# A change to a kernel

A Trainium2 kernel in raw Bass. Each change is traced through the code before it is run; then its result is given, and at the end why.

## The inputs

From the reference program:

~~~python
kernel_name = 'mk_seq_preln_d1_jaxref_r4_8678d0'
_drawn_inputs = setup_inputs
def setup_inputs(seed: int=0):
    np.random.seed(seed)
    _w = jnp.asarray
    def _L0_attn_setup():
        import math
        import jax, jax.numpy as jnp
        import numpy as np
        N_HEADS = 8
        EPS = 1e-05
        key = jax.random.key(seed)
        ks = jax.random.split(key, 5)
        B, L, D = (4, 512, 256)
        w_scale = 0.02
        return {'x': jax.random.normal(ks[0], (B, L, D), dtype=jnp.float32), 'Wq': jax.random.normal(ks[1], (D, D), dtype=jnp.float32) * w_scale, 'Wk': jax.random.normal(ks[2], (D, D), dtype=jnp.float32) * w_scale, 'Wv': jax.random.normal(ks[3], (D, D), dtype=jnp.float32) * w_scale, 'Wo': jax.random.normal(ks[4], (D, D), dtype=jnp.float32) * w_scale, 'gn_weight': jnp.ones((D,), dtype=jnp.float32), 'gn_bias': jnp.zeros((D,), dtype=jnp.float32)}
    _L0_attn_in = _L0_attn_setup()
    def _L0_ffn_setup():
        import jax, jax.numpy as jnp
        import numpy as np
        MAX_VAL = 100.0
        key = jax.random.key(seed)
        k1, k2, k3 = jax.random.split(key, 3)
        B, S, D_IN, D_OUT = (4, 2048, 256, 256)
        x = jax.random.normal(k1, (B, S, D_IN), dtype=jnp.float32)
        weights = jax.random.normal(k2, (D_OUT, D_IN), dtype=jnp.float32)
        scale = jnp.ones((D_OUT,), dtype=jnp.float32)
        bias = jax.random.normal(k3, (D_OUT,), dtype=jnp.float32)
        return {'x': x, 'weights': weights, 'scale': scale, 'bias': bias}
    _L0_ffn_in = _L0_ffn_setup()
    _d = {'L0_attn_x': _L0_attn_in['x'], 'L0_attn_Wq': _L0_attn_in['Wq'], 'L0_attn_Wk': _L0_attn_in['Wk'], 'L0_attn_Wv': _L0_attn_in['Wv'], 'L0_attn_Wo': _L0_attn_in['Wo'], 'L0_attn_gn_weight': _L0_attn_in['gn_weight'], 'L0_attn_gn_bias': _L0_attn_in['gn_bias'], 'L0_ffn_weights': _L0_ffn_in['weights'], 'L0_ffn_scale': _L0_ffn_in['scale'], 'L0_ffn_bias': _L0_ffn_in['bias']}
    _x0 = _d['L0_attn_x']
    _d['L0_attn_x'] = jax.random.normal(jax.random.fold_in(jax.random.key(seed), 1), (8, 512, 256), dtype=_x0.dtype)
    del _x0
    return _d
def setup_inputs(seed=0):
    import zlib
    import numpy as np
    out = dict(_drawn_inputs(seed))
    spreads = {'L0_attn_gn_weight': (1.0, 0.2),
     'L0_attn_gn_bias': (0.0, 0.298),
     'L0_ffn_scale': (1.0, 0.2)}
    factors = {}
    for name, (base, spread) in spreads.items():
        noise = np.random.default_rng([zlib.crc32(name.encode()), seed]).standard_normal(out[name].shape)
        drawn = base * np.exp(spread * noise) if base else spread * noise
        out[name] = jnp.asarray(drawn.astype(out[name].dtype))
    for name, factor in factors.items():
        out[name] = (out[name] * factor).astype(out[name].dtype)
    return out
~~~

## The kernel

This version passes the check below. Parts that the changes do not touch are left out, as marked.

~~~python
from contextlib import ExitStack
import numpy as np
import concourse.bass as bass
from concourse import mybir
F32 = mybir.dt.float32
F16 = mybir.dt.float16
ALU = mybir.AluOpType
ACT = mybir.ActivationFunctionType
P = 128
B = 8
L = 512
D = 256
H = 8
DH = D // H
KC = D // P
HG = P // DH
NT = L // P
EPS = 1e-5
MAX_VAL = 100.0
class Seq:
    def __init__(self, offset, turn=None):
        self.offset, self.turn = offset, turn
        self.parity = offset % 2
    def __add__(self, k):
        return Seq(self.offset + k, self.turn)
    def count(self, each, more=0):
        fixed = self.offset * each + more
        return fixed if self.turn is None else self.turn * (2 * each) + fixed
    def same_parity_count(self, each, more=0):
        fixed = self.offset // 2 * each + more
        return fixed if self.turn is None else self.turn * each + fixed
    def is_(self, n):
        return self.turn is None and self.offset == n
def build(nc, x, wq_n, wk_n, wv_n, wo_t, ffn_t, columns, decay_q, decay_k, squares, out):
    x_v = x.rearrange("b (j p) c -> b p j c", p=P)
    out_v = out.rearrange("b (j p) c -> b p j c", p=P)
    halves = lambda w: w.rearrange("(k p) n -> p k n", p=P)
    with ExitStack() as ctx:
        def sb(name, shape, dt=F32):
            return ctx.enter_context(nc.sbuf_tensor(name, shape, dt))
        def sem(name):
            return ctx.enter_context(nc.semaphore(name))
# ... lines 43 to 65 left out
        dk = sb("dk", [P, KC, L])
        sq = sb("sq", [P, 4, P])
        ident, causal, same_head, head_avg = (sq[:, n, :] for n in range(4))
        neg_half = sb("neg_half", [P, NT])
        dve_gate, pool_gate = sb("dve_gate", [P, 1]), sb("pool_gate", [P, 1])
        xs = [sb(f"xs{p}", [P, NT, D]) for p in range(2)]
# ... lines 72 to 76 left out
        xn = sb("xn", [P, NT, D])
        xh = sb("xh", [P, KC, L], F16)
        xl = sb("xl", [P, KC, L], F16)
        qT = sb("qT", [P, KC, L])
        kT = sb("kT", [P, KC, L])
# ... lines 82 to 87 left out
        gm = sb("gm", [P, KC])
        gv = sb("gv", [P, KC])
        gmean = sb("gmean", [P, KC])
        ga = sb("ga", [P, KC])
        gdev = sb("gdev", [P, KC])
        gdev2 = sb("gdev2", [P, KC])
        gz = sb("gz", [P, KC])
        gve = sb("gve", [P, KC])
# ... lines 96 to 99 left out
        yn = sb("yn", [P, KC, L])
        yh = sb("yh", [P, KC, L], F16)
        yl = sb("yl", [P, KC, L], F16)
        x1 = [sb(f"x1_{p}", [P, NT, D]) for p in range(2)]
# ... lines 104 to 114 left out
        res = [sb(f"res{p}", [P, NT, D]) for p in range(2)]
        ps = ctx.enter_context(nc.psum_tensor("ps", [P, 8, 512], F32))
        Y, STATE, MISC = 4, 6, 7
        w_in, squares_in = sem("w_in"), sem("squares_in")
        x_in = [sem(f"x_in{p}") for p in range(2)]
        stored = [sem(f"stored{p}") for p in range(2)]
# ... lines 121 to 123 left out
        xnT_ps, q_ps, k_ps, v_ps = sem("xnT_ps"), sem("q_ps"), sem("k_ps"), sem("v_ps")
        gn_ps, wo_ps, ktok_ps = sem("gn_ps"), sem("wo_ps"), sem("ktok_ps")
# ... lines 126 to 130 left out
        q_sb, k_sb = sem("q_sb"), sem("k_sb")
        gn_st = sem("gn_st")
        x1_sb = sem("x1_sb")
        aggr2, ln2_st = sem("aggr2"), sem("ln2_st")
        masked = sem("masked")
        state_sb = sem("state_sb")
        xl_sb, yh_sb, yl_sb = sem("xl_sb"), sem("yh_sb"), sem("yl_sb")
        lo_sb, clip_sb = sem("lo_sb"), sem("clip_sb")
        xh_sb, v_sb, yn_sb, ktok_sb = sem("xh_sb"), sem("v_sb"), sem("yn_sb"), sem("ktok_sb")
        hi_sb, fT_sb = sem("hi_sb"), sem("fT_sb")
        const_ok, x_copied = sem("const_ok"), sem("x_copied")
        rs1_ok, xn_ok, grs_ok, rs2_ok, nb2_ok, xn2_ok, res_ok = (
            sem(n) for n in ("rs1_ok", "xn_ok", "grs_ok", "rs2_ok", "nb2_ok", "xn2_ok", "res_ok"))
        xn2b_ok = sem("xn2b_ok")
        UNITS = NT * KC
        GN_STEPS = 16
        UNIT = 1024.0
        FITS = 2.0 ** 14
        FREE = 1
        N_W = 5 * 16
        def steps(eng, step):
            step(Seq(0), True)
            with eng.Fori(0, (B - 2) // 2) as r:
                odd = Seq(1, r)
                step(odd, True)
                step(odd + 1, True)
            step(Seq(B - 1), True, last=True)
            step(Seq(B), False, last=True)
        block = ctx.enter_context(nc.Block())
        @block.sync
        def _(sp):
            def load_x(s):
                if not s.is_(1):
                    sp.wait_ge(xn_ok, (s + -1).count(1))
                    sp.wait_ge(x_copied, (s + -1).count(1))
                sp.dma_start(xs[s.parity][:, :, :], x_v[s.count(1)]).then_inc(x_in[s.parity], 16)
            sp.dma_start(xs[0][:, :, :], x_v[0]).then_inc(x_in[0], 16)
            rows = lambda w: w.rearrange("(g p) n -> p g n", p=P)
            sp.dma_start(wn[0][:, :, :], rows(wq_n)).then_inc(weight_in[0], 16)
            sp.dma_start(sq[:, :, :], squares.rearrange("n p m -> p n m")).then_inc(squares_in, 16)
            sp.dma_start(wn[1][:, :, :], rows(wk_n)).then_inc(weight_in[1], 16)
            sp.dma_start(wn[2][:, :, :], rows(wv_n)).then_inc(weight_in[2], 16)
            for sbuf, dram in ((dq, halves(decay_q)), (dk, halves(decay_k)), (cols, columns),
                               (wo, halves(wo_t)), (wf, halves(ffn_t))):
                sp.dma_start(sbuf[:, :, :], dram).then_inc(w_in, 16)
            sp.dma_start(xs[1][:, :, :], x_v[1]).then_inc(x_in[1], 16)
            def step(cur, has_cur, last=False):
                if cur.is_(0):
                    return
                if not last:
                    load_x(cur + 1)
            steps(sp, step)
            for p in range(2):
                sp.wait_ge(stored[p], 16 * (B // 2) + FREE)
        @block.tensor
        def _(pe):
            def xn_transposes(s, kc):
                if kc == 0:
                    pe.wait_ge(xn_ok, s.count(1, 1))
                for j in range(NT):
                    mm = pe.transpose(ps[:, MISC, j * P:(j + 1) * P], xn[:, j, kc * P:(kc + 1) * P], ident)
                mm.then_inc(xnT_ps, 1)
            PARTS = ((0, 0), (0, 1), (1, 0))
            def project_qk(s, m, bank, done, g):
                n = 0
                for pw, px in PARTS:
                    for kc in range(KC):
                        mm = pe.matmul(ps[:, bank + g, :], w16T[m][:, pw, kc, g * P:(g + 1) * P],
                                       (xh, xl)[px][:, kc, :], start=(n == 0), stop=(n == 3 * KC - 1))
                        n += 1
                mm.then_inc(done, 1)
            def project_v(s, half):
                bank = (MISC, STATE)[half]
                for j in range(2):
                    t, n = 2 * half + j, 0
                    for px, pw in PARTS:
                        for kc in range(KC):
                            mm = pe.matmul(ps[:, bank, j * D:(j + 1) * D], (xh, xl)[px][:, kc, t * P:(t + 1) * P],
                                           w16T[2][:, pw, kc, :], start=(n == 0), stop=(n == 3 * KC - 1))
                            n += 1
                mm.then_inc(v_ps, 1)
            def out_projection(s, half):
                for j in range(2):
                    t, n = 2 * half + j, 0
                    for py, pw in PARTS:
                        for kc in range(KC):
                            mm = pe.matmul(ps[:, Y + half, j * D:(j + 1) * D], (yh, yl)[py][:, kc, t * P:(t + 1) * P],
                                           wo16[:, pw, kc, :], start=(n == 0), stop=(n == 3 * KC - 1))
                            n += 1
                mm.then_inc(wo_ps, 1)
            def k_transposes(s, half):
                for j in range(2):
                    c = 2 * half + j
                    for g in range(KC):
                        mm = pe.transpose(ps[:, 2 + half, j * D + g * P:j * D + (g + 1) * P],
                                          kT[:, g, c * P:(c + 1) * P], ident)
                mm.then_inc(ktok_ps, 1)
            def scores(s, u):
                c, g = divmod(u, KC)
                for h in range(HG):
                    rows = slice(h * DH, (h + 1) * DH)
                    mm = pe.matmul(ps[:, h, 0:P], kT[rows, g, c * P:(c + 1) * P], qT[rows, g, c * P:(c + 1) * P],
                                   start=True, stop=True)
                mm.then_inc(scores_ps, 1)
            def update_state(s, c):
                if c == 0:
                    pe.wait_ge(v_sb, s.count(2, 2))
                    pe.wait_ge(ktok_sb, s.count(2, 1))
                else:
                    pe.wait_ge(state_sb, s.count(3, c))
                for g in range(KC):
                    mm = pe.matmul(ps[:, STATE, g * P:(g + 1) * P], ktok[:, c, g * P:(g + 1) * P],
                                   v[:, c, g * P:(g + 1) * P], start=(c == 0 and g == 0), stop=(c == NT - 2),
                                   skip_group_check=True)
                mm.then_inc(state_ps, 1)
            def outputs(s, u):
                c, g = divmod(u, KC)
                ys = ps[:, Y + g, c * P:(c + 1) * P]
                if c:
                    if g == 0:
                        pe.wait_ge(state_sb, s.count(3, c))
                    pe.matmul(ys, state[(c - 1) % 2][:, g, :], qT[:, g, c * P:(c + 1) * P],
                              start=True, stop=False, skip_group_check=True)
                for h in range(HG):
                    mm = pe.matmul(ps[h * DH:(h + 1) * DH, Y + g, c * P:(c + 1) * P],
                                   v[:, c, g * P + h * DH:g * P + (h + 1) * DH], probs[u % 2][:, h, :],
                                   start=(c == 0), stop=True, skip_group_check=True)
                if c == NT - 1:
                    mm.then_inc(y_ps, 1)
            def xn2_transposes(s, kc):
                if kc == 0:
                    pe.wait_ge(xn2_ok, s.count(1, 1 + FREE))
                    pe.wait_ge(xn2b_ok, s.count(1, 1))
                for j in range(NT):
                    mm = pe.transpose(ps[:, MISC, j * P:(j + 1) * P], xn2[:, j, kc * P:(kc + 1) * P], ident)
                mm.then_inc(xn2T_ps, 1)
            def ffn(s, o):
                n = 0
                for part in (hi, lo):
                    for kc in range(KC):
                        mm = pe.matmul(ps[:, MISC, :], wsign[:, kc, o * P:(o + 1) * P], part[:, kc, :],
                                       start=(n == 0), stop=(n == 2 * KC - 1))
                        n += 1
                mm.then_inc(ffn_ps, 1)
            def back_transposes(s, half):
                for j in range(2):
                    t = 2 * half + j
                    for o in range(KC):
                        mm = pe.transpose(ps[:, MISC, j * D + o * P:j * D + (o + 1) * P],
                                          fT[:, o, t * P:(t + 1) * P], ident)
                mm.then_inc(back_ps, 1)
            def misc(n, cur, has_cur, last):
                prev = cur + -1
                has_prev = not (cur.is_(0))
                if n is None:
                    return
                if n < 2 and not last:
                    nxt = cur + 1
                    if n == 0:
                        pe.wait_ge(v_sb, cur.count(2, 1))
                    else:
                        pe.wait_ge(xl_sb, nxt.count(2, 1))
                    xn_transposes(nxt, n)
                if not has_prev:
                    return
                if n == 2:
                    if not last:
                        pe.wait_ge(xl_sb, cur.count(2, 4))
                    elif has_cur:
                        pe.wait_ge(v_sb, cur.count(2, 1))
                    xn2_transposes(prev, 0)
                if n == 3:
                    pe.wait_ge(lo_sb, prev.count(2, 1))
                    xn2_transposes(prev, 1)
                if n == 4:
                    pe.wait_ge(lo_sb, prev.count(2, 2))
                    ffn(prev, 0)
                if n == 5:
                    pe.wait_ge(fT_sb, prev.count(2, 1))
                    ffn(prev, 1)
                if n == 6:
                    pe.wait_ge(fT_sb, prev.count(2, 2))
                    back_transposes(prev, 0)
                if n == 7:
                    pe.wait_ge(clip_sb, prev.count(2, 1 + FREE))
                    back_transposes(prev, 1)
            MISC_AT = (1, None, 2, 3, 4, 5, 6, 7)
            def step(cur, has_cur, last=False):
                has_prev = not cur.is_(0)
                prev = cur + -1
                if has_cur:
                    pe.wait_ge(xl_sb, cur.count(2, 2))
                    if has_prev:
                        pe.wait_ge(masked, cur.count(UNITS))
                    for g in range(KC):
                        project_qk(cur, 0, 0, q_ps, g)
                if has_prev:
                    pe.wait_ge(gn_st, prev.count(GN_STEPS, 6))
                    if not cur.is_(1):
                        pe.wait_ge(clip_sb, prev.count(2, FREE))
                    pe.matmul(ps[:, MISC, 0:KC], head_avg, gm[:, :], start=True, stop=True).then_inc(gn_ps, 1)
                if has_cur:
                    project_qk(cur, 1, 2, k_ps, 0)
                if has_prev:
                    pe.wait_ge(gn_st, prev.count(GN_STEPS, 10))
                    pe.matmul(ps[:, MISC, 0:KC], head_avg, gz[:, :], start=True, stop=True).then_inc(gn_ps, 1)
                if has_cur:
                    project_qk(cur, 1, 2, k_ps, 1)
                    if has_prev:
                        pe.wait_ge(gn_st, prev.count(GN_STEPS, 11))
                    project_v(cur, 0)
                    if has_prev:
                        pe.wait_ge(state_sb, cur.count(3))
                    project_v(cur, 1)
                if has_prev:
                    if cur.is_(1):
                        pe.wait_ge(wo_ok, 1)
                    pe.wait_ge(yl_sb, prev.count(2, 2))
                    for half in range(2):
                        out_projection(prev, half)
                if has_cur:
                    pe.wait_ge(k_sb, cur.count(2, 2))
                    for half in range(2):
                        k_transposes(cur, half)
                    misc(0, cur, has_cur, last)
                    update_state(cur, 0)
                    pe.wait_ge(q_sb, cur.count(2, 2))
                    pe.wait_ge(ktok_sb, cur.count(2, 2))
                    scores(cur, 0)
                    for u in range(UNITS):
                        c, g = divmod(u, KC)
                        pe.wait_ge(masked, cur.count(UNITS, u + 1))
                        if u + 1 < UNITS:
                            scores(cur, u + 1)
                        if has_prev and c == 0:
                            pe.wait_ge(x1_sb, prev.count(2, 1 + g))
                        outputs(cur, u)
                        if g == 0 and 0 < c < NT - 1:
                            update_state(cur, c)
                        misc(MISC_AT[u], cur, has_cur, last)
                else:
                    for n in range(2, 8):
                        misc(n, cur, has_cur, last)
            pe.wait_ge(squares_in, 16)
            for m in range(3):
                pe.wait_ge(w16_ok, m + 1)
                bank = ps[:, m, :].bitcast(F16).rearrange("p (h k d) -> p h k d", h=2, k=KC)
                for part in range(2):
                    for kc in range(KC):
                        for g in range(KC):
                            mm = pe.transpose(bank[:, part, kc, g * P:(g + 1) * P],
                                              w16[m][:, part, g, kc * P:(kc + 1) * P], ident16[:, :])
                mm.then_inc(wT_ps, 1)
                if m == 0:
                    xn_transposes(Seq(0), 0)
                    pe.wait_ge(xl_sb, 1)
                    xn_transposes(Seq(0), 1)
            pe.wait_ge(wT_sb, 3)
            steps(pe, step)
        @block.vector
        def _(dve):
            def ln_tile(j, src, st, aggr):
                dve.bn_stats(st[:, j, :], src[:, j, :]).then_inc(aggr, 1)
            def ln_sums(s, st, mv, nm, ve, aggr, done):
# ... lines 395 to 398 left out
                dve.wait_ge(aggr, s.count(2 * NT, 2 * NT))
                dve.tensor_scalar(ve[:, :], mv[:, :, 1], EPS, None, ALU.add).then_inc(done, 1)
                dve.tensor_scalar(nm[:, :], mv[:, :, 0], -1.0, None, ALU.mult).then_inc(done, 1)
            def ln1_tiles(s, tiles):
                if 0 in tiles:
                    dve.wait_ge(x_in[s.parity], s.same_parity_count(16, 16))
                    if not s.is_(0):
                        dve.wait_ge(xn_ok, s.count(1))
                for j in tiles:
                    ln_tile(j, xs[s.parity], st1, aggr1)
            def ln1_sums(s):
                ln_sums(s, st1, mv1, nm1, ve1, aggr1, ln1_st)
            def ln2_tile(s, j):
                dve.wait_ge(x1_sb, s.count(2, 1 + j // 2))
                if j == 0 and not s.is_(0):
                    dve.wait_ge(xn2_ok, s.count(1, FREE))
                    dve.wait_ge(xn2T_ps, s.count(2, FREE))
                ln_tile(j, x1[s.parity], st2, aggr2)
            def ln2_sums(s):
                ln_sums(s, st2, mv2, nm2, ve2, aggr2, ln2_st)
            def decayed(s, g, bank, seen, table, dst, done):
                dve.wait_ge(seen, s.count(2, g + 1))
                dve.tensor_tensor(dst[:, g, :], ps[:, bank + g, :], table[:, g, :], ALU.mult).then_inc(done, 1)
            def gn_row(s, g):
                dve.wait_ge(y_ps, s.count(2, g + 1))
                dve.bn_stats(gst[:, g, :], ps[:, Y + g, :]).then_inc(gn_st, 1)
            def gn_rows(s):
                dve.wait_ge(gn_st, s.count(GN_STEPS, 2))
                dve.memset(dve_gate[:, :], 0.0)
                for g in range(KC):
                    dve.bn_aggr(gmv[:, g, :], gst[:, g, :]).then_inc(gn_st, 1)
                dve.wait_ge(gn_st, s.count(GN_STEPS, 4))
                dve.tensor_tensor(gm[:, :], gmv[:, :, 0], unscale[:, 2, :], ALU.mult).then_inc(gn_st, 1)
                dve.tensor_tensor(gv[:, :], gmv[:, :, 1], unscale_v2[:, :], ALU.mult).then_inc(gn_st, 1)
            def gn_deviation(s):
                dve.wait_ge(gn_ps, s.count(2, 1))
                dve.tensor_tensor(gdev[:, :], ps[:, MISC, 0:KC], gm[:, :], ALU.subtract).then_inc(gn_st, 1)
                dve.tensor_copy(gmean[:, :], ps[:, MISC, 0:KC]).then_inc(gn_st, 1)
                dve.wait_ge(gn_st, s.count(GN_STEPS, 8))
                dve.tensor_tensor(gdev2[:, :], gdev[:, :], gdev[:, :], ALU.mult).then_inc(gn_st, 1)
                dve.wait_ge(gn_st, s.count(GN_STEPS, 9))
                dve.tensor_tensor(gz[:, :], gdev2[:, :], gv[:, :], ALU.add).then_inc(gn_st, 1)
            def gn_variance(s):
                dve.wait_ge(gn_ps, s.count(2, 2))
                dve.tensor_scalar(gve[:, :], ps[:, MISC, 0:KC], EPS, None, ALU.add).then_inc(gn_st, 1)
            def gn_affine(s):
                dve.wait_ge(grs_ok, s.count(1, 1))
                dve.tensor_tensor(ga[:, :], grs[:, :], gn_cols[:, 0, :], ALU.mult).then_inc(gn_st, 1)
                dve.wait_ge(gn_st, s.count(GN_STEPS, 12))
                dve.tensor_tensor(gscale[:, :], ga[:, :], unscale[:, 2, :], ALU.mult).then_inc(gn_st, 1)
                dve.tensor_tensor(gms[:, :], gmean[:, :], ga[:, :], ALU.mult).then_inc(gn_st, 1)
                dve.wait_ge(gn_st, s.count(GN_STEPS, 14))
                dve.tensor_tensor(gbias[:, :], gn_cols[:, 1, :], gms[:, :], ALU.subtract).then_inc(gn_st, 2)
            def split_yn(s):
                for g in range(KC):
                    dve.wait_ge(yn_sb, s.count(2, g + 1))
                    dve.tensor_copy(yh[:, g, :], yn[:, g, :]).then_inc(yh_sb, 1)
                for g in range(KC):
                    dve.wait_ge(yh_sb, s.count(2, g + 1))
                    dve.tensor_tensor(yl[:, g, :], yn[:, g, :], yh[:, g, :], ALU.subtract).then_inc(yl_sb, 1)
            def residual(s, half):
                dve.wait_ge(wo_ps, s.count(2, half + 1))
                if half == 0:
                    dve.wait_ge(x_copied, s.count(1, 1))
                j = slice(2 * half, 2 * half + 2)
                dve.scalar_tensor_tensor(x1[s.parity][:, j, :], ps[:, Y + half, :].rearrange("p (j c) -> p j c", j=2),
                                         out_scale[:, :], x1[s.parity][:, j, :], ALU.mult, ALU.add).then_inc(x1_sb, 1)
            def mask(s, u):
                dve.wait_ge(scores_ps, s.count(UNITS, u + 1))
                dve.tensor_tensor(probs[u % 2][:, :, :], ps[:, 0:HG, 0:P],
                                  causal.rearrange("p (a t) -> p a t", a=1).broadcast_to([P, HG, P]),
                                  ALU.mult).then_inc(masked, 1)
            def copy_state(s, c):
                dve.wait_ge(state_ps, s.count(3, c + 1))
                dve.tensor_tensor(state[c % 2][:, :, :], ps[:, STATE, 0:KC * P].rearrange("p (g n) -> p g n", g=KC),
                                  same_head.rearrange("p (a t) -> p a t", a=1).broadcast_to([P, KC, P]),
                                  ALU.mult).then_inc(state_sb, 1)
            def xn_low(s, kc):
                dve.wait_ge(xh_sb, s.count(2, kc + 1))
                dve.tensor_tensor(xl[:, kc, :], ps[:, MISC, :], xh[:, kc, :], ALU.subtract).then_inc(xl_sb, 1)
            def low_part(s, kc):
                dve.wait_ge(hi_sb, s.count(2, kc + 1))
                dve.tensor_tensor(lo[:, kc, :], ps[:, MISC, :], hi[:, kc, :], ALU.subtract).then_inc(lo_sb, 1)
            def clip(s, half):
                dve.wait_ge(back_ps, s.count(2, half + 1))
                if half == 0 and not (s.is_(0)):
                    dve.wait_ge(res_ok, s.count(1, FREE))
                dve.tensor_scalar(clipped[:, 2 * half:2 * half + 2, :],
                                  ps[:, MISC, :].rearrange("p (j c) -> p j c", j=2),
                                  MAX_VAL, -MAX_VAL, ALU.min, ALU.max).then_inc(clip_sb, 1)
            def step(cur, has_cur, last=False):
                has_prev = not (cur.is_(0))
                prev = cur + -1
                if has_prev:
                    gn_rows(prev)
                if has_cur:
                    decayed(cur, 0, 0, q_ps, dq, qT, q_sb)
                if not last:
                    ln1_tiles(cur + 1, (0, 1))
                if has_prev:
                    gn_deviation(prev)
                if has_cur:
                    decayed(cur, 1, 0, q_ps, dq, qT, q_sb)
                if has_prev:
                    gn_variance(prev)
                if not last:
                    ln1_tiles(cur + 1, (2, 3))
                if has_prev:
                    gn_affine(prev)
                if not last:
                    ln1_sums(cur + 1)
                if has_cur:
                    for g in range(KC):
                        decayed(cur, g, 2, k_ps, dk, kT, k_sb)
                if has_prev:
                    split_yn(prev)
                    for half in range(2):
                        residual(prev, half)
                        for j in range(2):
                            ln2_tile(prev, 2 * half + j)
                    ln2_sums(prev)
                if not has_cur:
                    low_part(prev, 0)
                    low_part(prev, 1)
                    clip(prev, 0)
                    clip(prev, 1)
                    return
                for u in range(UNITS):
                    mask(cur, u)
                    if u in (0, 3, 5):
                        copy_state(cur, u // 2)
                    if u in (0, 2) and not last:
                        xn_low(cur + 1, u // 2)
                    if u in (3, 4) and has_prev:
                        low_part(prev, u - 3)
                    if u == 7:
                        gn_row(cur, 0)
                        if has_prev:
                            clip(prev, 0)
                            clip(prev, 1)
                        gn_row(cur, 1)
            ln1_tiles(Seq(0), range(NT))
            ln1_sums(Seq(0))
            chain = [0]
            def after(ins):
                chain[0] += 1
                ins.then_inc(set_up, 1)
                dve.wait_ge(set_up, chain[0])
            dve.wait_ge(squares_in, 16)
            after(dve.tensor_copy(ident16[:, :], ident))
            for m in range(3):
# ... lines 550 to 559 left out
                dve.tensor_tensor(w16[m][:, 1, :, :], wscaled[m][:, :, :], w16[m][:, 0, :, :],
                                  ALU.subtract).then_inc(w16_ok, 1)
                if m == 0:
                    xn_low(Seq(0), 0)
# ... lines 564 to 586 left out
            after(dve.tensor_scalar(wpos[:, :, :], wf[:, :, :], 0.0, 2.0, ALU.is_ge, ALU.mult))
            dve.tensor_scalar(wsign[:, :, :], wpos[:, :, :], -1.0, None, ALU.add).then_inc(wo_ok, 1)
            steps(dve, step)
        @block.scalar
        def _(act):
            def copy_xh(s, kc):
                act.wait_ge(xnT_ps, s.count(2, kc + 1))
                act.copy(xh[:, kc, :], ps[:, MISC, :]).then_inc(xh_sb, 1)
            def step(cur, has_cur, last=False):
                has_prev = not (cur.is_(0))
                prev = cur + -1
                if has_cur:
                    act.wait_ge(x_in[cur.parity], cur.same_parity_count(16, 16))
                    act.copy(x1[cur.parity][:, :, :], xs[cur.parity][:, :, :]).then_inc(x_copied, 1)
                if has_prev:
                    act.wait_ge(gn_st, prev.count(GN_STEPS, GN_STEPS))
                    for g in range(KC):
                        act.activation(yn[:, g, :], ps[:, Y + g, :], ACT.Identity, bias=gbias[:, g:g + 1],
                                       scale=gscale[:, g:g + 1]).then_inc(yn_sb, 1)
                if has_cur:
                    for half in range(2):
                        act.wait_ge(v_ps, cur.count(2, half + 1))
                        act.copy(v[:, 2 * half:2 * half + 2, :],
                                 ps[:, (MISC, STATE)[half], :].rearrange("p (j c) -> p j c", j=2)).then_inc(v_sb, 1)
                    for half in range(2):
                        act.wait_ge(ktok_ps, cur.count(2, half + 1))
                        act.copy(ktok[:, 2 * half:2 * half + 2, :],
                                 ps[:, 2 + half, :].rearrange("p (j c) -> p j c", j=2)).then_inc(ktok_sb, 1)
                if not last:
                    for kc in range(KC):
                        copy_xh(cur + 1, kc)
                if has_prev:
                    act.wait_ge(nb2_ok, prev.count(1, 1))
                    if not prev.is_(0):
                        act.wait_ge(xn2T_ps, prev.count(2, FREE))
                    for j in range(NT // 2, NT):
                        ins = act.activation(xn2[:, j, :], x1[prev.parity][:, j, :], ACT.Identity,
                                             bias=nb2[:, j:j + 1], scale=rs2[:, j:j + 1])
                    ins.then_inc(xn2b_ok, 1)
                    for kc in range(KC):
                        act.wait_ge(xn2T_ps, prev.count(2, kc + 1 + FREE))
                        act.copy(hi[:, kc, :], ps[:, MISC, :]).then_inc(hi_sb, 1)
                    for o in range(KC):
                        act.wait_ge(ffn_ps, prev.count(2, o + 1))
                        act.activation(fT[:, o, :], ps[:, MISC, :], ACT.Identity, bias=cols[:, 3, o:o + 1],
                                       scale=cols[:, 2, o:o + 1]).then_inc(fT_sb, 1)
                    act.wait_ge(res_ok, prev.count(1, 1 + FREE))
                    act.dma_start(out_v[prev.count(1)], res[prev.parity][:, :, :]).then_inc(stored[prev.parity], 16)
            for m in range(3):
                act.wait_ge(wT_ps, m + 1)
                act.copy(w16T[m][:, :, :, :].rearrange("p h k d -> p (h k d)"),
                         ps[:, m, :].bitcast(F16)).then_inc(wT_sb, 1)
                if m == 0:
                    for kc in range(KC):
                        copy_xh(Seq(0), kc)
            act.wait_ge(w_in, N_W)
            steps(act, step)
        @block.gpsimd
# ... lines 645 to 671 left out
            def step(cur, has_cur, last=False):
                has_prev = not (cur.is_(0))
                prev = cur + -1
                if has_prev:
                    pool.wait_ge(gn_st, prev.count(GN_STEPS, 11))
                    pool.tensor_tensor(grs[:, :], gve[:, :], neg_half[:, 0:KC], ALU.pow).then_inc(grs_ok, 1)
                if not last:
                    norm1(cur + 1)
                if has_prev:
                    norm2(prev)
                    pool.wait_ge(clip_sb, prev.count(2, 2 + FREE))
                    if not prev.is_(0):
                        pool.wait_ge(stored[prev.parity], prev.same_parity_count(16, FREE))
                    pool.tensor_tensor(res[prev.parity][:, :, :], clipped[:, :, :], x1[prev.parity][:, :, :],
                                       ALU.add).then_inc(res_ok, 1)
# ... lines 687 to 702 left out
def by_partition(vectors):
    return np.stack(vectors).reshape(len(vectors), KC, P).transpose(2, 0, 1)
def kernel(**inputs):
# ... lines 706 to 720 left out
    aps = [nc.dram_tensor(k, v.shape, _mybir.dt.from_np(v.dtype), kind="ExternalInput").ap() for k, v in given.items()]
    res = nc.dram_tensor("res_out", given["x"].shape, _mybir.dt.from_np(given["x"].dtype), kind="ExternalOutput").ap()
# ... lines 723 to 726 left out
~~~

## The check

Each version is built for the chip and then run in the instruction-level simulator with its race detector on. The run must end, and the outputs must be finite and agree with the reference within bounds. A version can fail by a data race, a semaphore race, a deadlock, NaN or inf, wrong values, a read of memory that it has not written, or a refusal by the build. The simulator fills memory that was never written with NaN and refuses most reads of bytes that still belong to an earlier tile. The race detector takes semaphore waits and drains, with what follows from them, as order. Queue order serves between TensorE's matmuls and transposes, except in the row-tile case below; on another engine it does not order a compute instruction's write after an earlier compute instruction's read, whatever the distance. It also counts as data races, when nothing orders them, two engines on one PSUM bank and 32-partition quadrant, reads included; two matmuls from different row tiles of one tiling mode into one bank and quadrant; and two Pool instructions in which different Q7 cores both read or both write the same 16 partitions, the cores being counted from each operand's start partition. A wait on an engine's compute instruction covers its earlier compute instructions. Most reads of SBUF or PSUM bytes last written under another tensor's name are refused, padding included.

## Change 1, to the kernel above

~~~diff
--- before.py
+++ after.py
@@ -179,6 +179,9 @@
                     return
                 if not last:
                     load_x(cur + 1)
+                prev = cur + -1
+                sp.wait_ge(res_ok, prev.count(1, 1 + FREE))
+                sp.dma_start(out_v[prev.count(1)], res[prev.parity][:, :, :]).then_inc(stored[prev.parity], 16)
             steps(sp, step)
             for p in range(2):
                 sp.wait_ge(stored[p], 16 * (B // 2) + FREE)
@@ -187,17 +190,20 @@
             def xn_transposes(s, kc):
                 if kc == 0:
                     pe.wait_ge(xn_ok, s.count(1, 1))
+                else:
+                    pe.wait_ge(xl_sb, s.count(2, 1))
                 for j in range(NT):
-                    mm = pe.transpose(ps[:, MISC, j * P:(j + 1) * P], xn[:, j, kc * P:(kc + 1) * P], ident)
+                    mm = pe.transpose(ps[:, STATE, j * P:(j + 1) * P], xn[:, j, kc * P:(kc + 1) * P], ident)
                 mm.then_inc(xnT_ps, 1)
             PARTS = ((0, 0), (0, 1), (1, 0))
             def project_qk(s, m, bank, done, g):
-                n = 0
-                for pw, px in PARTS:
-                    for kc in range(KC):
+                for kc in range(KC):
+                    if m == 0 and g == 0:
+                        pe.wait_ge(xl_sb, s.count(2, kc + 1))
+                    for n, (pw, px) in enumerate(PARTS):
                         mm = pe.matmul(ps[:, bank + g, :], w16T[m][:, pw, kc, g * P:(g + 1) * P],
-                                       (xh, xl)[px][:, kc, :], start=(n == 0), stop=(n == 3 * KC - 1))
-                        n += 1
+                                       (xh, xl)[px][:, kc, :], start=(kc == 0 and n == 0),
+                                       stop=(kc == KC - 1 and n == len(PARTS) - 1))
                 mm.then_inc(done, 1)
             def project_v(s, half):
                 bank = (MISC, STATE)[half]
@@ -279,98 +285,83 @@
                         mm = pe.transpose(ps[:, MISC, j * D + o * P:j * D + (o + 1) * P],
                                           fT[:, o, t * P:(t + 1) * P], ident)
                 mm.then_inc(back_ps, 1)
-            def misc(n, cur, has_cur, last):
-                prev = cur + -1
-                has_prev = not (cur.is_(0))
-                if n is None:
-                    return
-                if n < 2 and not last:
-                    nxt = cur + 1
-                    if n == 0:
-                        pe.wait_ge(v_sb, cur.count(2, 1))
-                    else:
-                        pe.wait_ge(xl_sb, nxt.count(2, 1))
-                    xn_transposes(nxt, n)
-                if not has_prev:
-                    return
-                if n == 2:
-                    if not last:
-                        pe.wait_ge(xl_sb, cur.count(2, 4))
-                    elif has_cur:
-                        pe.wait_ge(v_sb, cur.count(2, 1))
-                    xn2_transposes(prev, 0)
-                if n == 3:
-                    pe.wait_ge(lo_sb, prev.count(2, 1))
-                    xn2_transposes(prev, 1)
-                if n == 4:
-                    pe.wait_ge(lo_sb, prev.count(2, 2))
-                    ffn(prev, 0)
-                if n == 5:
-                    pe.wait_ge(fT_sb, prev.count(2, 1))
-                    ffn(prev, 1)
-                if n == 6:
-                    pe.wait_ge(fT_sb, prev.count(2, 2))
-                    back_transposes(prev, 0)
-                if n == 7:
-                    pe.wait_ge(clip_sb, prev.count(2, 1 + FREE))
-                    back_transposes(prev, 1)
-            MISC_AT = (1, None, 2, 3, 4, 5, 6, 7)
+            def second_half(s, n):
+                if n == 0:
+                    xn2_transposes(s, 0)
+                elif n == 1:
+                    pe.wait_ge(lo_sb, s.count(2, 1))
+                    xn2_transposes(s, 1)
+                elif n == 2:
+                    pe.wait_ge(lo_sb, s.count(2, 2))
+                    ffn(s, 0)
+                elif n == 3:
+                    pe.wait_ge(fT_sb, s.count(2, 1))
+                    ffn(s, 1)
+                elif n == 4:
+                    pe.wait_ge(fT_sb, s.count(2, 2))
+                    back_transposes(s, 0)
+                elif n == 5:
+                    pe.wait_ge(clip_sb, s.count(2, 1 + FREE))
+                    back_transposes(s, 1)
             def step(cur, has_cur, last=False):
                 has_prev = not cur.is_(0)
                 prev = cur + -1
                 if has_cur:
-                    pe.wait_ge(xl_sb, cur.count(2, 2))
-                    if has_prev:
-                        pe.wait_ge(masked, cur.count(UNITS))
-                    for g in range(KC):
-                        project_qk(cur, 0, 0, q_ps, g)
+                    project_qk(cur, 0, 0, q_ps, 1)
                 if has_prev:
                     pe.wait_ge(gn_st, prev.count(GN_STEPS, 6))
-                    if not cur.is_(1):
+                    pe.matmul(ps[:, STATE, 0:KC], head_avg, gm[:, :], start=True, stop=True).then_inc(gn_ps, 1)
+                if has_cur:
+                    project_qk(cur, 1, 2, k_ps, 0)
+                if has_prev:
+                    pe.wait_ge(gn_st, prev.count(GN_STEPS, 10))
+                    pe.matmul(ps[:, STATE, 0:KC], head_avg, gz[:, :], start=True, stop=True).then_inc(gn_ps, 1)
+                if has_cur:
+                    project_qk(cur, 1, 2, k_ps, 1)
+                    if has_prev and not cur.is_(1):
                         pe.wait_ge(clip_sb, prev.count(2, FREE))
-                    pe.matmul(ps[:, MISC, 0:KC], head_avg, gm[:, :], start=True, stop=True).then_inc(gn_ps, 1)
-                if has_cur:
-                    project_qk(cur, 1, 2, k_ps, 0)
-                if has_prev:
-                    pe.wait_ge(gn_st, prev.count(GN_STEPS, 10))
-                    pe.matmul(ps[:, MISC, 0:KC], head_avg, gz[:, :], start=True, stop=True).then_inc(gn_ps, 1)
-                if has_cur:
-                    project_qk(cur, 1, 2, k_ps, 1)
+                    project_v(cur, 0)
                     if has_prev:
                         pe.wait_ge(gn_st, prev.count(GN_STEPS, 11))
-                    project_v(cur, 0)
-                    if has_prev:
-                        pe.wait_ge(state_sb, cur.count(3))
                     project_v(cur, 1)
+                    pe.wait_ge(k_sb, cur.count(2, 2))
+                    for half in range(2):
+                        k_transposes(cur, half)
                 if has_prev:
                     if cur.is_(1):
                         pe.wait_ge(wo_ok, 1)
                     pe.wait_ge(yl_sb, prev.count(2, 2))
-                    for half in range(2):
-                        out_projection(prev, half)
-                if has_cur:
-                    pe.wait_ge(k_sb, cur.count(2, 2))
-                    for half in range(2):
-                        k_transposes(cur, half)
-                    misc(0, cur, has_cur, last)
-                    update_state(cur, 0)
+                    out_projection(prev, 0)
+                if has_cur:
                     pe.wait_ge(q_sb, cur.count(2, 2))
                     pe.wait_ge(ktok_sb, cur.count(2, 2))
                     scores(cur, 0)
-                    for u in range(UNITS):
-                        c, g = divmod(u, KC)
-                        pe.wait_ge(masked, cur.count(UNITS, u + 1))
-                        if u + 1 < UNITS:
-                            scores(cur, u + 1)
-                        if has_prev and c == 0:
-                            pe.wait_ge(x1_sb, prev.count(2, 1 + g))
-                        outputs(cur, u)
-                        if g == 0 and 0 < c < NT - 1:
-                            update_state(cur, c)
-                        misc(MISC_AT[u], cur, has_cur, last)
-                else:
-                    for n in range(2, 8):
-                        misc(n, cur, has_cur, last)
+                if has_prev:
+                    out_projection(prev, 1)
+                if not has_cur:
+                    pe.wait_ge(clip_sb, prev.count(2, FREE))
+                    for n in range(6):
+                        second_half(prev, n)
+                    return
+                update_state(cur, 0)
+                for u in range(UNITS):
+                    c, g = divmod(u, KC)
+                    pe.wait_ge(masked, cur.count(UNITS, u + 1))
+                    if u + 1 < UNITS:
+                        scores(cur, u + 1)
+                    if has_prev and c == 0:
+                        pe.wait_ge(x1_sb, prev.count(2, 1 + g))
+                    outputs(cur, u)
+                    if g == 0 and 0 < c < NT - 1:
+                        update_state(cur, c)
+                    if u == 7 and not last:
+                        project_qk(cur + 1, 0, 0, q_ps, 0)
+                    if u >= 2 and has_prev:
+                        second_half(prev, u - 2)
+                    if u in (5, 6) and not last:
+                        if u == 5:
+                            pe.wait_ge(state_sb, cur.count(3, 3))
+                        xn_transposes(cur + 1, u - 5)
             pe.wait_ge(squares_in, 16)
             for m in range(3):
                 pe.wait_ge(w16_ok, m + 1)
@@ -382,10 +373,10 @@
                                               w16[m][:, part, g, kc * P:(kc + 1) * P], ident16[:, :])
                 mm.then_inc(wT_ps, 1)
                 if m == 0:
-                    xn_transposes(Seq(0), 0)
-                    pe.wait_ge(xl_sb, 1)
-                    xn_transposes(Seq(0), 1)
+                    for kc in range(KC):
+                        xn_transposes(Seq(0), kc)
             pe.wait_ge(wT_sb, 3)
+            project_qk(Seq(0), 0, 0, q_ps, 0)
             steps(pe, step)
         @block.vector
         def _(dve):
@@ -432,15 +423,15 @@
                 dve.tensor_tensor(gv[:, :], gmv[:, :, 1], unscale_v2[:, :], ALU.mult).then_inc(gn_st, 1)
             def gn_deviation(s):
                 dve.wait_ge(gn_ps, s.count(2, 1))
-                dve.tensor_tensor(gdev[:, :], ps[:, MISC, 0:KC], gm[:, :], ALU.subtract).then_inc(gn_st, 1)
-                dve.tensor_copy(gmean[:, :], ps[:, MISC, 0:KC]).then_inc(gn_st, 1)
+                dve.tensor_tensor(gdev[:, :], ps[:, STATE, 0:KC], gm[:, :], ALU.subtract).then_inc(gn_st, 1)
+                dve.tensor_copy(gmean[:, :], ps[:, STATE, 0:KC]).then_inc(gn_st, 1)
                 dve.wait_ge(gn_st, s.count(GN_STEPS, 8))
                 dve.tensor_tensor(gdev2[:, :], gdev[:, :], gdev[:, :], ALU.mult).then_inc(gn_st, 1)
                 dve.wait_ge(gn_st, s.count(GN_STEPS, 9))
                 dve.tensor_tensor(gz[:, :], gdev2[:, :], gv[:, :], ALU.add).then_inc(gn_st, 1)
             def gn_variance(s):
                 dve.wait_ge(gn_ps, s.count(2, 2))
-                dve.tensor_scalar(gve[:, :], ps[:, MISC, 0:KC], EPS, None, ALU.add).then_inc(gn_st, 1)
+                dve.tensor_scalar(gve[:, :], ps[:, STATE, 0:KC], EPS, None, ALU.add).then_inc(gn_st, 1)
             def gn_affine(s):
                 dve.wait_ge(grs_ok, s.count(1, 1))
                 dve.tensor_tensor(ga[:, :], grs[:, :], gn_cols[:, 0, :], ALU.mult).then_inc(gn_st, 1)
@@ -449,13 +440,11 @@
                 dve.tensor_tensor(gms[:, :], gmean[:, :], ga[:, :], ALU.mult).then_inc(gn_st, 1)
                 dve.wait_ge(gn_st, s.count(GN_STEPS, 14))
                 dve.tensor_tensor(gbias[:, :], gn_cols[:, 1, :], gms[:, :], ALU.subtract).then_inc(gn_st, 2)
-            def split_yn(s):
-                for g in range(KC):
-                    dve.wait_ge(yn_sb, s.count(2, g + 1))
-                    dve.tensor_copy(yh[:, g, :], yn[:, g, :]).then_inc(yh_sb, 1)
-                for g in range(KC):
-                    dve.wait_ge(yh_sb, s.count(2, g + 1))
-                    dve.tensor_tensor(yl[:, g, :], yn[:, g, :], yh[:, g, :], ALU.subtract).then_inc(yl_sb, 1)
+            def split_yn(s, g):
+                dve.wait_ge(yn_sb, s.count(2, g + 1))
+                dve.tensor_copy(yh[:, g, :], yn[:, g, :]).then_inc(yh_sb, 1)
+                dve.wait_ge(yh_sb, s.count(2, g + 1))
+                dve.tensor_tensor(yl[:, g, :], yn[:, g, :], yh[:, g, :], ALU.subtract).then_inc(yl_sb, 1)
             def residual(s, half):
                 dve.wait_ge(wo_ps, s.count(2, half + 1))
                 if half == 0:
@@ -475,7 +464,7 @@
                                   ALU.mult).then_inc(state_sb, 1)
             def xn_low(s, kc):
                 dve.wait_ge(xh_sb, s.count(2, kc + 1))
-                dve.tensor_tensor(xl[:, kc, :], ps[:, MISC, :], xh[:, kc, :], ALU.subtract).then_inc(xl_sb, 1)
+                dve.tensor_tensor(xl[:, kc, :], ps[:, STATE, :], xh[:, kc, :], ALU.subtract).then_inc(xl_sb, 1)
             def low_part(s, kc):
                 dve.wait_ge(hi_sb, s.count(2, kc + 1))
                 dve.tensor_tensor(lo[:, kc, :], ps[:, MISC, :], hi[:, kc, :], ALU.subtract).then_inc(lo_sb, 1)
@@ -491,33 +480,29 @@
                 prev = cur + -1
                 if has_prev:
                     gn_rows(prev)
+                    gn_deviation(prev)
                 if has_cur:
                     decayed(cur, 0, 0, q_ps, dq, qT, q_sb)
-                if not last:
-                    ln1_tiles(cur + 1, (0, 1))
-                if has_prev:
-                    gn_deviation(prev)
+                if has_prev:
+                    gn_variance(prev)
                 if has_cur:
                     decayed(cur, 1, 0, q_ps, dq, qT, q_sb)
-                if has_prev:
-                    gn_variance(prev)
-                if not last:
-                    ln1_tiles(cur + 1, (2, 3))
+                    decayed(cur, 0, 2, k_ps, dk, kT, k_sb)
                 if has_prev:
                     gn_affine(prev)
-                if not last:
-                    ln1_sums(cur + 1)
-                if has_cur:
-                    for g in range(KC):
-                        decayed(cur, g, 2, k_ps, dk, kT, k_sb)
-                if has_prev:
-                    split_yn(prev)
-                    for half in range(2):
-                        residual(prev, half)
-                        for j in range(2):
-                            ln2_tile(prev, 2 * half + j)
+                if has_cur:
+                    decayed(cur, 1, 2, k_ps, dk, kT, k_sb)
+                if has_prev:
+                    split_yn(prev, 0)
+                    split_yn(prev, 1)
+                    residual(prev, 0)
+                    ln2_tile(prev, 0)
+                if not has_cur:
+                    ln2_tile(prev, 1)
+                    residual(prev, 1)
+                    ln2_tile(prev, 2)
+                    ln2_tile(prev, 3)
                     ln2_sums(prev)
-                if not has_cur:
                     low_part(prev, 0)
                     low_part(prev, 1)
                     clip(prev, 0)
@@ -527,16 +512,29 @@
                     mask(cur, u)
                     if u in (0, 3, 5):
                         copy_state(cur, u // 2)
-                    if u in (0, 2) and not last:
-                        xn_low(cur + 1, u // 2)
-                    if u in (3, 4) and has_prev:
-                        low_part(prev, u - 3)
+                    if has_prev:
+                        if u == 0:
+                            ln2_tile(prev, 1)
+                            residual(prev, 1)
+                            ln2_tile(prev, 2)
+                            ln2_tile(prev, 3)
+                            ln2_sums(prev)
+                        if u in (3, 4):
+                            low_part(prev, u - 3)
+                        if u == 7:
+                            clip(prev, 0)
+                    if not last:
+                        if u in (1, 2):
+                            ln1_tiles(cur + 1, (2 * u - 2, 2 * u - 1))
+                            if u == 2:
+                                ln1_sums(cur + 1)
+                        if u in (6, 7):
+                            xn_low(cur + 1, u - 6)
                     if u == 7:
                         gn_row(cur, 0)
+                        gn_row(cur, 1)
                         if has_prev:
-                            clip(prev, 0)
                             clip(prev, 1)
-                        gn_row(cur, 1)
             ln1_tiles(Seq(0), range(NT))
             ln1_sums(Seq(0))
             chain = [0]
@@ -591,18 +589,20 @@
         def _(act):
             def copy_xh(s, kc):
                 act.wait_ge(xnT_ps, s.count(2, kc + 1))
-                act.copy(xh[:, kc, :], ps[:, MISC, :]).then_inc(xh_sb, 1)
+                act.copy(xh[:, kc, :], ps[:, STATE, :]).then_inc(xh_sb, 1)
             def step(cur, has_cur, last=False):
                 has_prev = not (cur.is_(0))
                 prev = cur + -1
-                if has_cur:
-                    act.wait_ge(x_in[cur.parity], cur.same_parity_count(16, 16))
-                    act.copy(x1[cur.parity][:, :, :], xs[cur.parity][:, :, :]).then_inc(x_copied, 1)
                 if has_prev:
                     act.wait_ge(gn_st, prev.count(GN_STEPS, GN_STEPS))
                     for g in range(KC):
                         act.activation(yn[:, g, :], ps[:, Y + g, :], ACT.Identity, bias=gbias[:, g:g + 1],
                                        scale=gscale[:, g:g + 1]).then_inc(yn_sb, 1)
+                if has_cur:
+                    act.wait_ge(x_in[cur.parity], cur.same_parity_count(16, 16))
+                    if has_prev:
+                        act.wait_ge(res_ok, prev.count(1, FREE))
+                    act.copy(x1[cur.parity][:, :, :], xs[cur.parity][:, :, :]).then_inc(x_copied, 1)
                 if has_cur:
                     for half in range(2):
                         act.wait_ge(v_ps, cur.count(2, half + 1))
@@ -612,9 +612,6 @@
                         act.wait_ge(ktok_ps, cur.count(2, half + 1))
                         act.copy(ktok[:, 2 * half:2 * half + 2, :],
                                  ps[:, 2 + half, :].rearrange("p (j c) -> p j c", j=2)).then_inc(ktok_sb, 1)
-                if not last:
-                    for kc in range(KC):
-                        copy_xh(cur + 1, kc)
                 if has_prev:
                     act.wait_ge(nb2_ok, prev.count(1, 1))
                     if not prev.is_(0):
@@ -626,12 +623,13 @@
                     for kc in range(KC):
                         act.wait_ge(xn2T_ps, prev.count(2, kc + 1 + FREE))
                         act.copy(hi[:, kc, :], ps[:, MISC, :]).then_inc(hi_sb, 1)
-                    for o in range(KC):
+                for o in range(KC):
+                    if has_prev:
                         act.wait_ge(ffn_ps, prev.count(2, o + 1))
                         act.activation(fT[:, o, :], ps[:, MISC, :], ACT.Identity, bias=cols[:, 3, o:o + 1],
                                        scale=cols[:, 2, o:o + 1]).then_inc(fT_sb, 1)
-                    act.wait_ge(res_ok, prev.count(1, 1 + FREE))
-                    act.dma_start(out_v[prev.count(1)], res[prev.parity][:, :, :]).then_inc(stored[prev.parity], 16)
+                    if not last:
+                        copy_xh(cur + 1, o)
             for m in range(3):
                 act.wait_ge(wT_ps, m + 1)
                 act.copy(w16T[m][:, :, :, :].rearrange("p h k d -> p (h k d)"),
~~~

### Trace

1. Inventory, in diff order.
- SP: the output store moves here, waiting `res_ok`; it touches `res`, `stored`.
- PE `xn_transposes`: bank 7 (MISC) becomes bank 6 (STATE), with an `xl_sb` wait inside for kc=1.
- `project_qk`: kc becomes the outer loop, with `xl_sb` waits per kc for m=0, g=0.
- `misc` becomes `second_half`, n=0..5, on bank 7.
- PE `step`: the gn matmuls use bank 6; q group 0 of the next sequence is issued at u=7; v, k transposes, output projection and scores are reordered; xn transposes come at u=5,6.
- PE setup: q group 0 of sequence 0 is issued ahead of the steps.
- DVE: gn and `xn_low` read bank 6; `split_yn` is per g; ln1, ln2, residual, clip and gn rows are reordered.
- ACT: `copy_xh` reads bank 6 and alternates with `fT`; the `x1` copy follows yn behind a `res_ok` wait; the store is removed.

2. Can SP block its own loads? At cur=1, `load_x(2)` waits for `xn_ok` and `x_copied` at 1, both about sequence 0. Then `res_ok` >= 0+1+FREE is awaited and output 0 stored. At cur=4, x5 is loaded before the wait for res(3). ln1 of sequence 5 runs in DVE step 4 and needs only that load. Step 3's SP wait was for res(2), produced in step 3, so no cycle forms. At cur=7 output 6 is stored, at cur=8 output 7. Per parity, four stores give 64+FREE, the final wait. Pool waits on `stored[...]` before rewriting `res`, so the stores of one parity do not overlap.

3. Does the moved `x1` copy race with the old contents? For cur=4 it overwrites parity 0, last used by sequence 2. `res_ok` >= prev.count(1, FREE) = 4 means res(0..2) are done with FREE counted. res(2) follows clip(2), which follows back transposes, ffn, xn2 transposes and `xn2b_ok`; ACT's own earlier reads and DVE's ln2 reads are therefore covered. With prev=0 the initial FREE meets it. Residual(prev) waits for `x_copied` of prev, a step older.

4. Bank 6 by hand, middle step cur=3. The gn matmul on entry follows the `xl_sb` waits up to kc+1=2 in `project_qk(cur + 1, 0, 0, q_ps, 0)` of step 2, so both xn halves have been read by ACT and DVE. The second gn matmul waits for gn_st 10, past both reads of the first. `project_v(cur,1)` waits for gn_st 11, past the variance read. `update_state(cur,0)` waits v_sb 2. Updates 1 and 2 wait for state_sb 1 and 2. The transpose at u=5 waits `state_sb, cur.count(3, 3)`, and the one at u=6 waits xl_sb 1. The removed wait for state_sb before `project_v(cur,1)` is implied. In step 8 no transposes came before, but gn_st 6 is incremented on DVE after copy_state 2 of sequence 7. Nothing unordered remains in this bank.

5. Bank 7. `project_v(cur,0)` waits for `clip_sb` at prev.count(2, FREE), hence both clips of prev-1. v half 0 is read by ACT; `update_state(cur,0)` waits v_sb 2 before u=2 brings xn2 transpose 0. Then lo_sb 1, lo_sb 2, fT_sb 1, fT_sb 2 and clip_sb 1+FREE guard successive overwrites. Step 8 has its own clip wait. `cur.is_(1)` is false inside the Fori, where the sequence has a turn, so the FREE form is used and is met. In step 0 no second half runs and the bank has not been used by the printed PE setup.

6. Banks 0 to 3. The early q matmul writes bank 0 at u=7, after `masked` reaches u+1=8 for this sequence; that mask read all four banks. q group 1 and the k groups at the next step's start are covered by the same wait. k transposes wait for k_sb 2, and scores wait for q_sb 2 and ktok_sb 2. Setup's q matmul comes after wT_sb 3, so the fp16 transposes in bank 0 have been copied and w16T exists. The seq-0 `xn_low` for kc=1 lies in omitted DVE lines, but the old first step also waited for xl_sb 2. The start flag falls on (kc 0, n 0) and stop on (kc 1, n 2); six matmuls form one group.

7. Banks 4 and 5. `out_projection` waits yl_sb 2; the new `split_yn(1)` waits yn_sb 2, so both yn reads are over. Projection 1 is now behind scores 0 but has its own bank 5. Outputs at u=0 and u=1 wait for x1_sb 1 and 2. gn_row 0 reads bank 4 while output 7 writes only bank 5.

8. Is there a cycle at u=0..2? DVE does residual 0, mask 0, copy_state 0, then residual 1. PE has issued out_projection 1 and update_state 0 without waiting for mask 0. PE u=1 needs mask 1, which follows residual 1, already fed. At u=2 PE stops for `xn2_ok`; Pool does norm1(cur+1) first, needing ln1 sums from DVE u=2, which needs only scores 2, issued at PE u=1, and x already loaded. It clears.

9. Is there a cycle at u=5..7? ACT runs fT0, copy_xh0, fT1, copy_xh1. PE u=5 issues ffn 1, then waits copy_state 2 (DVE u=5, fed by update 2 at PE u=4) and transposes 0. fT1 then finds ffn_ps 2. PE u=6 issues scores 7, output 6, back 0 after fT_sb 2, then waits xl_sb 1 from DVE u=6, which requires copy_xh0 only. DVE u=7 does mask 7, clip 0 (back 0 issued), xn_low 1, gn rows, clip 1. PE u=7 issues output 7, q after xl_sb 2, then back 1 after clip 0. Every wait has a source issued ahead.

10. SBUF reuse under the reorder. qT group 0 is rewritten after q_ps, whose matmul follows output 7 on PE. xh and xl are rewritten after xnT_ps of the next sequence, which follows the v projections. yh and yl are rewritten after residual 1 waited wo_ps 2. ACT rewrites yn after gn_st 16, behind DVE's old reads. Does clip 1, now behind gn_row 1, lose cover from the gn_st wait? `clipped` is next written after `res_ok`, which follows Pool's read and both clips. ln1 buffers keep the `xn_ok` wait, ln2 buffers the `xn2_ok` and `xn2T_ps` waits.

11. Omitted in part: constants, kernel, ln_sums, norm1, norm2. Norm1's guard on `xn` is unseen, but its input sums now follow mask 2 of cur, whose scores follow the transposes of cur on PE, so that reuse is ordered by printed lines.

12. Weighing: no fault was found. The riskiest new access is the xn transpose into bank 6 at u=5, closed by `pe.wait_ge(state_sb, cur.count(3, 3))`; next is the early q matmul in bank 0, closed by the masked wait at u=7. The forecast is a pass, with some doubt left for the unseen norm lines.

Verdict before the run: it passes the check (chance of passing: 88 in 100).

### Result

The version passed the check.

## Why change 1 passed

A near version failed with a data race:

~~~text
RaceCondition: Single-core race (core 0)
READ(x1_0) without proper synchronization with prior op WRITE(x1_0) which is Activation instruction #28, but this READ is only synchronized with Activation instructions through #27.
Prior Instruction I-1893 : ACT TensorCopy wait:S[x_in0]>=R[Activation_tmp_1890] out=[dt.float32@x1_0_set:[[1024, 128], [1, 1024]]] in=[dt.float32@xs0_set:[[1024, 128], [1, 1024]]]  update:S[x_copied]++1
Current Instruction I-2051 :  PL TensorTensor wait:S[stored0]>=R[Pool_tmp_2048] out=[dt.float32@res0_set:[[1024, 128], [1, 1024]]] in=[dt.float32@clipped_set:[[1024, 128], [1, 1024]], dt.float32@x1_0_set:[[1024, 128], [1, 1024]]] op=AluOpType.add  update:S[res_ok]++1
~~~

From that version to this one:

~~~diff
--- before.py
+++ after.py
@@ -594,7 +594,4 @@
                 has_prev = not (cur.is_(0))
                 prev = cur + -1
-                if has_cur:
-                    act.wait_ge(x_in[cur.parity], cur.same_parity_count(16, 16))
-                    act.copy(x1[cur.parity][:, :, :], xs[cur.parity][:, :, :]).then_inc(x_copied, 1)
                 if has_prev:
                     act.wait_ge(gn_st, prev.count(GN_STEPS, GN_STEPS))
@@ -602,4 +599,9 @@
                         act.activation(yn[:, g, :], ps[:, Y + g, :], ACT.Identity, bias=gbias[:, g:g + 1],
                                        scale=gscale[:, g:g + 1]).then_inc(yn_sb, 1)
+                if has_cur:
+                    act.wait_ge(x_in[cur.parity], cur.same_parity_count(16, 16))
+                    if has_prev:
+                        act.wait_ge(res_ok, prev.count(1, FREE))
+                    act.copy(x1[cur.parity][:, :, :], xs[cur.parity][:, :, :]).then_inc(x_copied, 1)
                 if has_cur:
                     for half in range(2):
~~~

The delicate place is the reuse of `x1[cur.parity]`: ACT copies sequence s+2 over the tensor that Pool reads for sequence s in the `res` add. Before the change, ACT waited `res_ok` at `prev.count(1, 1 + FREE)` ahead of its output store, so its next step's copy came after that add. Change 1 moves store and wait to SP, which leaves ACT needing another order.

This version has `act.wait_ge(res_ok, prev.count(1, FREE))` before the copy. At cur=4 it asks for 4: FREE plus the adds of sequences 0, 1 and 2. The copy also sits behind the wait for all GN_STEPS. That orders it as well: `gn_affine` waits `grs_ok`, and Pool computes `grs` of prev after the `res` add of prev-1. No run tests the `gn_st` order alone.

The near version copies at the top of the step behind `x_in` only. Its message names that pair: I-1893, ACT writing `x1_0` after waiting on `x_in0`, and I-2051, Pool reading `x1_0` for `res0`. The rule, from the check, is that the detector takes semaphore waits, with what follows from them, as order.

On a chip. No chip run of this version is shown, and a pass in the simulator leaves that open.

The trace in hindsight. The forecast was right. Step 3 closed the risk that the near version exposes, with the right count of 4 at cur=4. It did not see that the full `gn_st` wait orders the copy too. Step 12 ranked the bank 6 transpose first, though step 3 covered the place where the near version broke.

Step 2 is false in "needs only that load": `ln1_tiles` for sequence 5 also waits `xn_ok` at 5. Pool's `norm1(4)`, called in its step 3, supplies that count, so this makes no cycle. Step 8 has the same gap: "needs only scores 2" and the loaded x leaves out this `xn_ok` wait of `ln1_tiles(cur + 1, ...)`, which `norm1(cur)` met a step before.

Step 11 and the Pool part of step 8 rested partly on left-out norm lines; step 6 on left-out setup lines. The pass settles those doubts for the simulator only.

To carry over. When a DMA store and its wait move to another engine, list what the old engine did later under that wait, here the overwrite of `x1` two sequences on, and find the wait that now orders it after the last reader.
